# A change to a kernel

A Trainium2 kernel in raw Bass. Each change is traced through the code before it is run; then its result is given, and at the end why.

## The inputs

From the reference program:

~~~python
kernel_name = 'mk_dlrm_tower_d1_rec_r8_4526d2'
~~~

The reference program's inputs, by name, type and shape:

~~~text
dense_ctx: float32 [512, 16]
ids: int32 [512, 32]
tbl_0: float32 [1250, 32]
tbl_1: float32 [1250, 32]
tbl_2: float32 [1250, 32]
tbl_3: float32 [125000, 32]
tbl_4: float32 [12500, 32]
tbl_5: float32 [1250, 32]
tbl_6: float32 [1000, 32]
tbl_7: float32 [12500, 32]
tbl_8: float32 [1250, 32]
tbl_9: float32 [1000, 32]
tbl_10: float32 [1250, 32]
tbl_11: float32 [125000, 32]
tbl_12: float32 [125000, 32]
tbl_13: float32 [1250, 32]
tbl_14: float32 [1250, 32]
tbl_15: float32 [1000, 32]
tbl_16: float32 [125000, 32]
tbl_17: float32 [125000, 32]
tbl_18: float32 [1250, 32]
tbl_19: float32 [1000, 32]
tbl_20: float32 [1250, 32]
tbl_21: float32 [1000, 32]
tbl_22: float32 [1000, 32]
tbl_23: float32 [12500, 32]
tbl_24: float32 [125000, 32]
tbl_25: float32 [1250, 32]
tbl_26: float32 [12500, 32]
tbl_27: float32 [1250, 32]
tbl_28: float32 [125000, 32]
tbl_29: float32 [1000, 32]
tbl_30: float32 [1000, 32]
tbl_31: float32 [1250, 32]
W_top1: float32 [272, 512]
b_top1: float32 [512]
W_top2: float32 [512, 256]
b_top2: float32 [256]
W_top3: float32 [256, 1]
L0_rec_filter_0: float32 [1, 1024, 128]
L0_rec_filter_1: float32 [1, 4096, 128]
~~~

## The kernel

This version passes the check below. Parts that the changes do not touch are left out, as marked.

~~~python
import concourse.bass as bass
from concourse import mybir
from contextlib import ExitStack
P = 128
BATCH, FIELDS, COLS, FEATS = 512, 32, 32, 128
BT = BATCH // P
J = 4
UPT = COLS // J
UNITS = BT * UPT
W = J * P
REP = P // FIELDS
CHUNKS = (FIELDS // 2) // REP
LAST = CHUNKS
PARTS = [(0, 2), (2, CHUNKS), (LAST, LAST + 1)]
# ... lines 15 to 19 left out
PICK_STEPS = [(g, k) for g, (per, _) in enumerate(PICKS) for k in range(per)]
RING = 4
HB = 4
SPT = FIELDS // HB
STEPS = J * SPT
SUMS = 2
YB = 6
TR = 2 * J
OWNERS = ["SVSVSVSV", "SVSVSVSV"]
# ... lines 29 to 35 stand in the diff
AT_PART, AT_PART_F0 = 5, 6
AT_HI5, AT_LO5, AT_HI, AT_LO, AT_Z1 = 10, 12, 20, 22, 23
AT_TRANSPOSE, AT_EVACUATE, AT_COPY = 17, 17, 0
# ... lines 39 to 44 stand in the diff
MAC0, SCALED0, SUMS0, FINISHED0 = YB * HB, YB * SUMS, TR, 1
def steps_of(who, q):
    if q < 0:
        return -sum(OWNER[i % STEPS] == who for i in range(q + 1, 0))
    return sum(OWNER[i % STEPS] == who for i in range(q + 1))
MACS_PU = HB * steps_of("V", STEPS - 1)
SCALED_PU = SUMS * steps_of("S", STEPS - 1)
def tree(n):
    sizes = []
    while n > 2:
        sizes.append((n, n // 2))
# ... lines 56 to 59 left out
def bank_before(q):
    n = UPT * STEPS
    return q - YB if q >= YB else max(x for x in range(n - YB, n) if x % YB == q) - n
def tower(nc, ids, tables, w1a, w1b, w1s, f1, eye, dense_t, wt1, bt1, wt2, bt2, wt3, out):
# ... lines 64 to 67 left out
    with ctx:
        def sb(name, shape, dt=f32):
            return ctx.enter_context(nc.sbuf_tensor(name, shape, dt))
        def sem(name):
            return ctx.enter_context(nc.semaphore(name))
        ids_all = sb("ids_all", [P, BT, FIELDS], i32)
        rows_tiles = [sb(f"rows{t}", [P, FIELDS, COLS]) for t in range(2)]
        rows = rows_tiles[0]
        x_tiles = [sb(f"x{t}", [P, UPT, J, FIELDS]) for t in range(2)]
        ident = sb("ident", [P, P])
        xt = sb("xt", [P, P])
        xt_dram = nc.dram_tensor("xt_dram", (2 * FIELDS, J, P), f32, kind="Internal").ap()
# ... lines 80 to 86 left out
        zq_hi = sb("zq_hi", [P, W], f32r)
        zq_lo = sb("zq_lo", [P, W], f32r)
        f0q_hi = sb("f0q_hi", [P, FEATS], f32r)
        f0q_lo = sb("f0q_lo", [P, FEATS], f32r)
        f1_hi = sb("f1_hi", [P, FIELDS * FEATS], f32r)
        f1_lo = sb("f1_lo", [P, FIELDS * FEATS], f32r)
        cur_hi = sb("cur_hi", [P, 2, W], f32r)
        cur_lo = sb("cur_lo", [P, 2, W], f32r)
        scaled = sb("scaled", [P, TR, ROWS, FEATS])
        sums = sb("sums", [P, 2, J, FEATS])
        scratch = scaled[:, :, :, :].rearrange("p t r n -> p (t r n)")
        f1_raw = scratch[:, 0:FIELDS * FEATS]
        fa, fb = [scratch[:, (FIELDS + o * CHUNKS) * FEATS:(FIELDS + (o + 1) * CHUNKS) * FEATS]
# ... lines 100 to 102 left out
        x_twice = scratch[:, first:first + J * 2 * FIELDS].rearrange("p (j f) -> p j f", j=J)
        x_turned = (scratch[:, first + J * 2 * FIELDS:first + J * 2 * FIELDS + (CHUNKS + 2) * W]
# ... lines 105 to 109 left out
        for per, fields in PICKS:
            size = len(fields) * per * COLS
            small.append(scratch[0:PV, picks_at:picks_at + size])
            picks_at += size
        n_picked = len(PICKED_FIELDS)
        homes = [b_flat, scratch[:, picks_at:], z[:, :, :].rearrange("p c n -> p (c n)")]
        for (per, fields), home in zip(PICKS, homes):
            size = 3 * len(fields) * per * COLS
            pieces.append(home[0:PV, 0:size // 2].bitcast(bf16).rearrange("p (r s d) -> p r s d", s=3, d=COLS))
        one_hot = scratch[:, TR * ROWS * FEATS - RING * W // 2:].bitcast(bf16).rearrange("p (r n) -> p r n", r=RING)
        diag = f1_lo[:, 0:n_picked * P].rearrange("p (i b) -> p i b", b=P)
# ... lines 121 to 124 left out
        ones = sb("ones", [P, P], f32r)
        row_of = sb("row_of", [P, sum(sorted({per for per, _ in PICKS}))], i32)
        row_of_f = sb("row_of_f", [P, sum(sorted({per for per, _ in PICKS}))])
        z1 = sb("z1", [P, J, P])
# ... lines 129 to 148 stand in the diff
        y_flat = [y[:, :, :].rearrange("p h n -> p (h n)") for y in y_ps]
        order = [(UPT * STEPS - YB + k) % YB for k in range(YB)]
        h1_ps, h2_ps = [[y_flat[bank] for bank in banks]
                        for banks in (order[:MLP1 // P], order[MLP1 // P:])]
# ... lines 153 to 156 left out
        mlp_in = sem("mlp_in")
        dense_cleared = sem("dense_cleared")
        dense_in = sem("dense_in")
# ... lines 160 to 177 left out
        permuted = sem("permuted")
# ... lines 179 to 184 left out
        xt_ready = sem("xt_ready")
        xt_stored = sem("xt_stored")
        a_loaded = sem("a_loaded")
        b_loaded = [sem(f"b{part}_loaded") for part in range(NP)]
# ... lines 189 to 195 left out
        cur_done = sem("cur_done")
# ... lines 197 to 199 left out
        z1_reduced = sem("z1_reduced")
# ... lines 201 to 203 left out
        pool_chain = sem("pool_chain")
        sums_done = sem("sums_done")
        last_sum_done = sem("last_sum_done")
        finished = sem("finished")
# ... lines 208 to 214 stand in the diff
        row_ready = sem("row_ready")
        row_copied = sem("row_copied")
        out_stored = sem("out_stored")
        block = ctx.enter_context(nc.Block())
        def batch_tiles(engine, body):
            for t in range(BT):
                body(t, t == BT - 1)
        ids_ps = [y_flat[g] for g in range(len(PICKS))]
        picked_ps = [y_flat[len(PICKS) + g][:, 0:len(fields) * 3 * COLS].rearrange("p (i s d) -> p i s d", s=3, d=COLS)
                     for g, (_, fields) in enumerate(PICKS)]
        first_of = [sum(len(fields) for _, fields in PICKS[:g]) for g in range(len(PICKS))]
        steps_to = [sum(per for per, _ in PICKS[:g + 1]) for g in range(len(PICKS))]
        def turn(copy, c):
            j0 = x_twice[:, :, 0:FIELDS]
            offset, step = (0, 0) if c < 0 else (FIELDS // 2, 0) if c == LAST else (REP * c, 1)
            src = bass.AP(j0.tensor, j0.offset + offset, [list(j0.ap[0]), [2 * FIELDS, J], [step, REP], [1, FIELDS]])
            return copy(x_turned[:, c + 1, :, :].rearrange("p j (g f) -> p j g f", g=REP), src)
        @block.sync
        def _(sp):
            sp.dma_start(ids_all[:, :, :], ids.rearrange("(t p) f -> p t f", p=P)).then_inc(ids_in, 16)
            sp.dma_start(ident[:, :], eye).then_inc(eye_in, 16)
            for g, (per, fields) in enumerate(PICKS):
                for i, h in enumerate(fields):
                    rows_of = tables[h].rearrange("(p k) d -> p (k d)", k=per)
                    for a, b in ((0, PV_MAIN), (PV_MAIN, PV)):
                        sp.dma_start(small[g][a:b, i * per * COLS:(i + 1) * per * COLS],
                                     rows_of[a:b, :]).then_inc(small_in[g], 16)
            sp.dma_start(fa[:, :, :], w1a).then_inc(f0_in, 16)
            sp.dma_start(fb[:, :, :], w1b).then_inc(f0_in, 16)
            sp.dma_start(f0s[:, :], w1s).then_inc(f0_in, 16)
            sp.dma_start(f1_raw.rearrange("m (h n) -> m h n", n=FEATS),
                         f1.rearrange("(h m) n -> m h n", m=FEATS)).then_inc(f1_in, 16)
            def spread(unit, first=False):
                here, stored, copied, made, loads_done = [v if first else sp.to_reg(v) for v in (
                    unit, unit * 32, unit - 1, unit * NP, unit * (16 * REP) - 16 * REP)]
                if not first:
                    sp.wait_ge(a_loaded, loads_done)
                    for part in range(NP):
                        sp.wait_ge(b_loaded[part], loads_done)
                sp.wait_ge(xt_ready, here)
                for half in range(2):
                    dst = xt_dram[half * FIELDS:(half + 1) * FIELDS, :, :]
                    sp.dma_start(bass.AP(dst.tensor, dst.offset, [[P, J], [W, FIELDS], [1, P]]),
                                 xt[:, :]).then_inc(xt_stored, 16)
                sp.wait_ge(xt_stored, stored)
                if not first:
                    sp.wait_ge(a_copied, copied)
                for g in range(REP):
                    src = xt_dram[0:FIELDS, :, :]
                    sp.dma_start(a_rows[g * FIELDS:(g + 1) * FIELDS, :],
                                 bass.AP(src.tensor, src.offset, [[W, FIELDS], [1, W]])).then_inc(a_loaded, 16)
                if not first:
                    sp.wait_ge(products, made)
                for part, (lo_c, hi_c) in enumerate(PARTS):
                    for g in range(REP):
                        group = slice(g * FIELDS, (g + 1) * FIELDS)
                        from_row = FIELDS // 2 if lo_c == LAST else REP * lo_c + g
                        src = xt_dram[from_row:from_row + FIELDS, :, :]
                        src = bass.AP(src.tensor, src.offset, [[W, FIELDS], [REP * W, hi_c - lo_c], [1, W]])
                        sp.dma_start(b_rows[group, lo_c:hi_c, :], src).then_inc(b_loaded[part], 16)
            spread(1, first=True)
            sp.wait_ge(dense_cleared, 2)
            for g in range(REP):
# ... lines 278 to 291 stand in the diff
        def _(pool):
            def gather(h, t):
                pool.indirect_dma_start(
                    out=rows_tiles[t % 2][:, h, :], out_offset=None, in_=tables[h],
                    in_offset=bass.IndirectOffsetOnAxis(ap=ids_all[:, t, h:h + 1], axis=0)).then_inc(gathered, 16)
            at = 0
            for per in sorted({per for per, _ in PICKS}):
                nc.gpsimd.iota(row_of[:, at:at + per], [[1, per]], base=0, channel_multiplier=per).then_inc(rows_counted, 1)
                at += per
# ... lines 301 to 309 left out
            def lower_part(unit):
                pool.wait_ge(zq_hi_done, unit)
                nc.gpsimd.tensor_tensor(zq_lo[:, :], z[:, 0, :], zq_hi[:, :].bitcast(f32),
                                        ALU.subtract).then_inc(zq_lo_done, 1)
            def add_up(unit, u, pair, tiles=2):
                last_step = (u * J + 2 * pair + tiles) * SPT - 1
                pool.wait_ge(scaled_done, (unit - u) * SCALED_PU + (SCALED0 + SUMS * steps_of("S", last_step)))
                pool.wait_ge(macs, (unit - u) * MACS_PU + (MAC0 + HB * steps_of("V", last_step)))
                first = (u % 2) * J + 2 * pair
                t = scaled[:, first:first + tiles, :, :]
                level = sum(len(x) for x in TREES[:pair])
                for n, half in TREES[pair]:
                    nc.gpsimd.tensor_tensor(t[:, :, 0:half, :], t[:, :, 0:half, :], t[:, :, n - half:n, :],
                                            ALU.add).then_inc(pool_chain, 1)
                    level += 1
                    if pair == 1 and n == TREES[1][0][0] and unit + 2 < UNITS:
                        lower_part(unit + 2)
                    pool.wait_ge(pool_chain, unit * LEVELS_PU + level)
                if pair == 0:
                    pool.wait_ge(finished, unit + 1)
                nc.gpsimd.tensor_tensor(sums[:, u % 2, 2 * pair:2 * pair + tiles, :], t[:, :, 0, :], t[:, :, 1, :],
                                        ALU.add).then_inc(sums_done, tiles)
            lower_part(1)
            def body(t, last):
                per_unit = GATHERS_FIRST if t == 0 else GATHERS
                h = GATHERS_AHEAD if t == 0 else sum(sum(n) for n in GATHERS[EARLY:])
                for u in range(UPT):
                    unit = t * UPT + u
                    if u == EARLY:
                        h = 0
# ... lines 340 to 345 stand in the diff
                                gather(h, to)
                                h += 1
            batch_tiles(pool, body)
        @block.tensor
        def _(pe):
            def transpose(unit, dg, need):
                pe.wait_ge(permuted, need)
                pe.wait_ge(products, unit * NP)
                pe.wait_ge(hi5_done, unit)
                pe.wait_ge(lo5_done, unit)
                nc.tensor.transpose(a_ps[:, 0:P], x_tiles[unit // UPT % 2][:, dg, :, :], ident[:, :]).then_inc(transposed, 1)
            def layer1(unit, c, first=False):
# ... lines 358 to 361 left out
                if c == 0 and not first:
                    pe.wait_ge(f0q_lo_done, 1)
                    pe.wait_ge(zq_hi_done, unit)
                    nc.tensor.matmul(cur_ps[:, :], f0q_hi[:, :], zq_hi[:, :], start=False, stop=False)
                    nc.tensor.matmul(cur_ps[:, :], f0q_lo[:, :], zq_hi[:, :], start=False, stop=False)
                    pe.wait_ge(zq_lo_done, unit)
                    nc.tensor.matmul(cur_ps[:, :], f0q_hi[:, :], zq_lo[:, :], start=False, stop=False)
                elif c < LAST:
                    part = [lo_c <= c < hi_c for lo_c, hi_c in PARTS].index(True)
                    pe.wait_ge(products, unit * NP + part + 1)
                    nc.tensor.matmul(cur_ps[:, :], f0[:, c, :], z[:, c, :],
                                     start=(c == (0 if first else 1)), stop=False)
                else:
                    pe.wait_ge(lo5_done, unit + 1)
                    nc.tensor.matmul(cur_ps[:, :], f0p[:, :], zp[:, :], start=False, stop=True).then_inc(cur_done, 1)
# ... lines 377 to 379 left out
            for g, (per, fields) in enumerate(PICKS):
# ... lines 381 to 383 left out
            for n, (g, k) in enumerate(PICK_STEPS):
# ... lines 385 to 388 left out
                for i in range(len(fields)):
                    last = nc.tensor.matmul(picked_ps[g][:, i, :, :].rearrange("p s d -> p (s d)"),
# ... lines 391 to 394 left out
                last.then_inc(picked, 1)
            pe.wait_ge(eye_in, 16)
            pe.wait_ge(joined, len(PICKS))
            for c in range(-1, CHUNKS + 1):
                by_act = c < CHUNKS - 1
                pe.wait_ge(turned[0] if by_act else turned[1], c + 2 if by_act else c - (CHUNKS - 2))
                dst = a_ps if c < 0 else y_flat[c]
                for j in range(J):
                    last = nc.tensor.transpose(dst[:, j * P:(j + 1) * P], x_turned[:, c + 1, j, :], ident[:, :])
                last.then_inc(first_transposed, 1)
                if c < 0:
                    pe.wait_ge(permuted, 1)
                    nc.tensor.transpose(y_flat[YB - 1][:, 0:P], x_tiles[0][:, 1, :, :], ident[:, :]).then_inc(first_transposed, 1)
# ... lines 408 to 411 left out
            pe.wait_ge(xt_ready, 1)
            pe.wait_ge(f1_split, 1)
            def body(t, last):
                for u in range(UPT):
                    unit = t * UPT + u
                    look, look2 = not (last and u == UPT - 1), not (last and u >= UPT - 2)
                    for q in range(STEPS):
                        j, c = q // SPT, q % SPT
# ... lines 420 to 425 stand in the diff
                            transpose(unit + 2, dg, 2 * ((unit + 2) // UPT) + (3 if first_part else 4))
                        if q == 0:
                            pe.wait_ge(hi_done, unit + 1)
                            pe.wait_ge(lo_done, unit + 1)
# ... lines 430 to 432 left out
                        if OWNER[before % STEPS] == "V":
                            pe.wait_ge(macs, t * (UPT * MACS_PU) + (MAC0 + HB * steps_of("V", before)))
                        else:
                            pe.wait_ge(scaled_done, t * (UPT * SCALED_PU) + (SCALED0 + SUMS * steps_of("S", before)))
                        bank = y_flat[step % YB]
                        cols = slice(c * W, (c + 1) * W)
                        hi = cur_hi[:, u % 2, j * P:(j + 1) * P]
                        lo = cur_lo[:, u % 2, j * P:(j + 1) * P]
                        nc.tensor.matmul(bank, hi, f1_hi[:, cols], start=True, stop=False)
# ... lines 442 to 490 stand in the diff
                act.wait_ge(transposed, unit - 1)
                act.wait_ge(xt_stored, unit * 32 - 32)
                nc.scalar.copy(xt[:, :], a_ps[:, 0:P]).then_inc(xt_ready, 1)
            def copy_a(unit):
                act.wait_ge(a_loaded, unit * (16 * REP))
                nc.scalar.copy(a_ps[:, :], a_rows[:, :]).then_inc(a_copied, 1)
            def upper_part(unit):
                act.wait_ge(products, unit * NP + 1)
                act.wait_ge(cur_done, unit)
                nc.scalar.copy(zq_hi[:, :], z[:, 0, :]).then_inc(zq_hi_done, 1)
            def hi5(unit):
                act.wait_ge(products, unit * NP + NP)
                nc.scalar.copy(zp[:, :], a_ps[:, :]).then_inc(hi5_done, 1)
            def hi(unit, parity):
                act.wait_ge(cur_done, unit + 1)
                nc.scalar.activation(cur_hi[:, parity, :], cur_ps[:, :], ACT.Relu).then_inc(hi_done, 1)
            def permute(a, b, t=0):
                nc.scalar.copy(x_tiles[t % 2][:, a:b, :, :].rearrange("p g j h -> p (g j) h"),
                               rows_tiles[t % 2][:, :, a * J:b * J].rearrange("p h d -> p d h")).then_inc(permuted, 1)
            def copy_low(g):
                act.wait_ge(picked, steps_to[g])
# ... lines 512 to 518 stand in the diff
            act.sem_inc(scaled_done, SCALED0)
            act.wait_ge(rows_counted, len({per for per, _ in PICKS}))
            nc.scalar.copy(row_of_f[:, :], row_of[:, :]).then_inc(picks_ready, 1)
            act.wait_ge(ids_in, 16)
            nc.scalar.copy(ids_f[:, :], ids_all[:, 0, :]).then_inc(picks_ready, 1)
            act.wait_ge(eye_in, 16)
            act.wait_ge(picks_ready, 2)
            for i in range(n_picked // 2):
                h = PICKED_FIELDS[i]
                nc.scalar.mul(diag[:, i, :], ident[:, :], ids_f[:, h:h + 1]).then_inc(diag_done[0], 1)
            for g in range(len(PICKS)):
# ... lines 530 to 532 left out
                for s, src in enumerate((upper, bytes_[:, :, :, 1], bytes_[:, :, :, 0])):
                    nc.scalar.copy(pieces[g][:, :, s, :], src).then_inc(cut, 1)
# ... lines 535 to 537 left out
            nc.scalar.copy(f1_hi[:, :], f1_raw).then_inc(f1_hi_done, 1)
# ... lines 539 to 541 left out
            for half in range(2):
                nc.scalar.copy(x_twice[:, :, half * FIELDS:(half + 1) * FIELDS],
                               rows[:, :, 0:J].rearrange("p h d -> p d h")).then_inc(doubled, 1)
            act.wait_ge(doubled, 2)
            for c in range(-1, CHUNKS - 1):
                if c == 0:
                    permute(1, 2)
                turn(nc.scalar.copy, c).then_inc(turned[0], 1)
                if c == 0:
                    act.wait_ge(first_transposed, 1)
                    nc.scalar.copy(a_first[:, :], a_ps[:, :]).then_inc(first_a, 1)
                    act.wait_ge(first_transposed, 2)
                    nc.scalar.copy(xt[:, :], y_flat[YB - 1][:, 0:P]).then_inc(xt_ready, 1)
# ... lines 555 to 558 left out
            def body(t, last):
                for u in range(UPT):
                    unit = t * UPT + u
                    look, look2 = not (last and u == UPT - 1), not (last and u >= UPT - 2)
                    for q in range(STEPS):
                        j, c = q // SPT, q % SPT
                        step = u * STEPS + q
                        if u == EARLY and not last and q in AT_PERMUTE:
                            half = AT_PERMUTE.index(q)
                            act.wait_ge(gathered, (t + 1) * (16 * FIELDS) + 16 * len(FIRST_GATHERS))
                            act.wait_ge(macs, t * UPT * MACS_PU + MAC0)
                            act.wait_ge(scaled_done, t * UPT * SCALED_PU + SCALED0)
                            permute(half * UPT // 2, (half + 1) * UPT // 2, t + 1)
                        if unit == 0 and q == AT_PERMUTE[0]:
                            permute(EARLY, UPT)
                        if look and q == AT_COPY:
                            copy_a(unit + 1)
                        if look2 and q == AT_EVACUATE:
                            evacuate(unit + 2)
                        if look and q == AT_PART:
# ... lines 579 to 585 stand in the diff
                        if OWNER[q] != "S":
                            continue
                        if c == 0:
                            act.wait_ge(sums_done, unit * J + (j + 1))
                        act.wait_ge(y_ready, t * (UPT * STEPS) + (step + 1))
                        row = HB * OWNER[j * SPT:q].count("S")
                        for r in range(HB):
                            h = c * HB + r
                            mul = nc.scalar.mul(scaled[:, (u % 2) * J + j, row + r, :],
                                                y_ps[step % YB][:, r, :], x_tiles[t % 2][:, u, j, h:h + 1])
# ... lines 596 to 613 stand in the diff
                n = 16 * REP
                lo_c, hi_c = PARTS[part]
                dve.wait_ge(b_loaded[part], unit * n)
                dve.wait_ge(a_copied, unit)
                if lo_c == LAST:
                    nc.vector.tensor_tensor(a_ps[:, :], a_ps[:, :], b_rows[:, LAST, :], ALU.mult).then_inc(products, 1)
                else:
                    a = a_ps[:, :]
# ... lines 622 to 624 left out
            def first_product(c):
                dve.wait_ge(first_a, 1)
                dve.wait_ge(first_transposed, c + 3)
                dst = a_ps[:, :] if c == LAST else z[:, c, :]
                made = nc.vector.tensor_tensor(dst, y_flat[c], a_first[:, :], ALU.mult)
                if any(c == hi_c - 1 for _, hi_c in PARTS):
                    made.then_inc(products, 1)
            def lo5(unit):
                half = slice(P // 2, P)
                dve.wait_ge(hi5_done, unit + 1)
                nc.vector.tensor_tensor(zp[half, :], a_ps[half, :], zp[half, :].bitcast(f32),
                                        ALU.subtract).then_inc(lo5_done, 1)
            def lo(unit, parity):
                dve.wait_ge(hi_done, unit + 1)
                nc.vector.scalar_tensor_tensor(cur_lo[:, parity, :], cur_ps[:, :], 0.0,
                                               cur_hi[:, parity, :].bitcast(f32), ALU.max,
                                               ALU.subtract).then_inc(lo_done, 1)
            def rest_of_dense(n):
                p_, raw, start, width = ((dense_p, dense_raw, 2 * FIELDS, 2 * FIELDS),
                                         (wt1_dp, wt1_d_raw, FIELDS, FIELDS),
                                         (wt1_dp, wt1_d_raw, 3 * FIELDS, FIELDS))[n]
                dve.wait_ge(dense_parted, 2)
                part = slice(start, start + width)
                nc.vector.tensor_tensor(p_[part, :], raw[part, :], p_[part, :].bitcast(f32),
                                        ALU.subtract).then_inc(dense_parted, 1)
            def add_z1(unit, u, t):
                flat = z1[:, :, :].rearrange("p j b -> p (j b)")
                if u == 0:
                    nc.vector.tensor_scalar(flat, cur_ps[:, :], 0.0, None, ALU.max).then_inc(z1_added, 1)
                else:
                    dve.wait_ge(z1_added, unit)
                    nc.vector.scalar_tensor_tensor(flat, cur_ps[:, :], 0.0, flat, ALU.max, ALU.add).then_inc(z1_added, 1)
                if u == UPT - 1:
                    dve.wait_ge(z1_added, unit + 1)
                    nc.vector.tensor_reduce(z1_all[:, bass.ts(t, P)], z1[:, :, :].rearrange("p j b -> p b j"),
                                            AX.X, ALU.add).then_inc(z1_reduced, 1)
            def finish(unit, parity, u, final=False):
# ... lines 662 to 666 left out
                else:
                    dve.wait_ge(finished, (unit + 1) + FINISHED0)
                    nc.vector.scalar_tensor_tensor(z2[:, :, :], sums[:, parity, :, :], 0.0, z2[:, :, :],
                                                   ALU.max, ALU.add).then_inc(finished, 1)
            def reduce_z2(unit, slot):
# ... lines 672 to 678 stand in the diff
            dve.wait_ge(eye_in, 16)
            nc.vector.tensor_scalar(ones[:, :], ident[:, :], 0.0, 1.0, ALU.mult, ALU.add).then_inc(ones_done, 1)
            dve.wait_ge(picks_ready, 2)
            for i in range(n_picked // 2, n_picked):
                h = PICKED_FIELDS[i]
                nc.vector.tensor_scalar(diag[:, i, :], ident[:, :], ids_f[:, h:h + 1], None,
                                        ALU.mult).then_inc(diag_done[1], 1)
            def join(g):
                mine = slice(first_of[g], first_of[g] + len(PICKS[g][1]))
                dve.wait_ge(low_copied, g + 1)
                nc.vector.scalar_tensor_tensor(low_word[:, mine, :], picked_ps[g][:, :, 1, :], 256.0, low[:, mine, :],
                                               ALU.mult, ALU.add).then_inc(low_joined, 1)
                dve.wait_ge(low_joined, g + 1)
                for i, h in enumerate(PICKS[g][1]):
                    done = nc.vector.tensor_tensor(rows[:, h, :].bitcast(i32), picked_ps[g][:, i, 0, :].bitcast(i32),
                                                   low_word[:, first_of[g] + i, :], ALU.bitwise_or)
                done.then_inc(joined, 1)
            widths = sorted({per for per, _ in PICKS})
            for n, (g, k) in enumerate(PICK_STEPS):
                per, fields = PICKS[g]
                size = len(fields) * P
                row = sum(w for w in widths if w < per) + k
# ... lines 701 to 703 left out
                nc.vector.tensor_scalar(one_hot[0:PV, n % RING, 0:size], ids_ps[g][0:PV, 0:size],
                                        row_of_f[0:PV, row:row + 1], None, ALU.is_equal).then_inc(one_hot_done, 1)
                if (g, k) == (1, PICKS[1][0] - 1):
                    dve.wait_ge(f0_in, 48)
                    nc.vector.tensor_tensor(f0[:, :, :], fa[:, :, :], fb[:, :, :], ALU.add).then_inc(f0_folded, 1)
# ... lines 709 to 712 left out
                    for r in (1, 3):
                        part = slice(r * FIELDS, (r + 1) * FIELDS)
                        nc.vector.tensor_tensor(f0p[part, :], f0s[part, :], f0p[part, :].bitcast(f32),
                                                ALU.subtract).then_inc(f0_parted, 1)
# ... lines 717 to 719 left out
            def rest_of_f1(half):
                cols = slice(half * FIELDS * FEATS // 2, (half + 1) * FIELDS * FEATS // 2)
                nc.vector.tensor_tensor(f1_lo[:, cols], f1_raw[:, cols], f1_hi[:, cols].bitcast(f32),
                                        ALU.subtract).then_inc(f1_split, 1)
# ... lines 724 to 732 left out
            def body(t, last):
                for u in range(UPT):
                    unit = t * UPT + u
                    look = not (last and u == UPT - 1)
                    for q in range(STEPS):
                        j, c = q // SPT, q % SPT
                        step = u * STEPS + q
                        if q == AT_FINISH:
                            finish(unit - 1, (u + 1) % 2, (u - 1) % UPT)
                            if u == 0:
                                reduce_z2(unit - 1, t)
                        if look and q in AT_PRODUCT:
                            product(unit + 1, AT_PRODUCT.index(q))
# ... lines 746 to 749 left out
                            nc.vector.tensor_copy(f0q_hi[:, :], f0[:, 0, :]).then_inc(f0q_hi_done, 1)
                        if unit == 0 and q == AT_PART_F0 + 4:
                            dve.wait_ge(f0q_hi_done, 1)
                            nc.vector.tensor_tensor(f0q_lo[:, :], f0[:, 0, :], f0q_hi[:, :].bitcast(f32),
# ... lines 754 to 759 stand in the diff
                            add_z1(unit + 1, (u + 1) % UPT, t)
                        if OWNER[q] != "V":
                            continue
                        start = "V" not in OWNER[j * SPT:q]
                        if start:
                            dve.wait_ge(scaled_done, t * (UPT * SCALED_PU)
                                        + (SCALED0 + SUMS * steps_of("S", u * STEPS + j * SPT - 1) + 1))
                        dve.wait_ge(y_ready, t * (UPT * STEPS) + (step + 1))
                        for r in range(HB):
                            h = c * HB + r
                            a = scaled[:, (u % 2) * J + j, r % SUMS, :]
                            if not (start and r < SUMS):
                                dve.wait_ge(macs, t * (UPT * MACS_PU)
                                            + (MAC0 + HB * steps_of("V", step - 1) + r - SUMS + 1))
                            nc.vector.scalar_tensor_tensor(a, y_ps[step % YB][:, r, :], x_tiles[t % 2][:, u, j, h:h + 1], a,
                                                           ALU.mult, ALU.add).then_inc(macs, 1)
            batch_tiles(dve, body)
            dve.wait_ge(scaled_done, SCALED0 + UNITS * SCALED_PU)
            dve.wait_ge(macs, MAC0 + UNITS * MACS_PU)
            last_rows = scaled[:, TR - 1, :, :].rearrange("p r n -> p n r")
            nc.vector.tensor_reduce(sums[:, (UNITS - 1) % 2, J - 1, :], last_rows, AX.X,
# ... lines 781 to 786 stand in the diff
    from concourse import mybir as _mybir
    from concourse.bass_utils import run_bass_kernel_spmd as _run
    nc = _bacc.Bacc("TRN2", target_bir_lowering=False, num_devices=1)
    arrays = {}
# ... lines 791 to 795 left out
    s = REP * _np.arange(CHUNKS)[None, :, None] + _np.arange(REP)[:, None, None]
# ... lines 797 to 799 left out
    pair_s = _np.tile(i * FIELDS + (i + FIELDS // 2) % FIELDS, REP)
    filter_0 = _np.asarray(inputs["L0_rec_filter_0"])[0]
    args = [
# ... lines 803 to 810 left out
        put("wt1", inputs["W_top1"]),
        put("bt1", _np.asarray(inputs["b_top1"]).reshape(MLP1 // P, P).T),
        put("wt2", inputs["W_top2"]),
        put("bt2", _np.asarray(inputs["b_top2"]).reshape(MLP2 // P, P).T),
        put("wt3", _np.asarray(inputs["W_top3"]).reshape(MLP2 // P, P).T),
    ]
    out = nc.dram_tensor("out", (BATCH, 1), _mybir.dt.float32, kind="ExternalOutput").ap()
# ... lines 818 to 820 left out
~~~

## The check

Each version is built for the chip and then run in the instruction-level simulator with its race detector on. The run must end, and the outputs must be finite and agree with the reference within bounds. A version can fail by a data race, a semaphore race, a deadlock, NaN or inf, wrong values, a read of memory that it has not written, or a refusal by the build. The simulator fills memory that was never written with NaN and refuses most reads of bytes that still belong to an earlier tile.

## Change 1, to the kernel above

~~~diff
--- before.py
+++ after.py
@@ -29,7 +29,7 @@
 OWNER = "".join(OWNERS[j // 2] for j in range(J))
 ROWS = max(o.count("S") for o in OWNERS) * HB
 MLP1, MLP2, DENSE = 512, 256, 16
-Z2_PARTS = [(0, BT - 1), (BT - 1, BT)]
+AHEAD = (BT - 1) * P
 AT_PERMUTE = [5, 12]
 AT_PRODUCT = [2, 5, 8]
 AT_LAYER1 = {9: 1, 11: 2, 13: 3, 16: 0, 18: LAST}
@@ -39,6 +39,9 @@
 AT_FINISH = 30
 AT_DENSE, AT_DENSE_REST = 24, 27
 EARLY = UPT - 2
+WEIGHTS_FROM = (BT - 1) * UPT
+AT_WT2, AT_WT1 = (UNITS - 3, (4, 14)), (UNITS - 2, (24, 28))
+AT_Z1_HI, AT_Z1_LO, AT_Z2T, AT_Z2T_HI, AT_Z2T_LO = 4, 8, 6, 12, 16
 GATHERS = [(2, 4), (2, 2), (2, 2), (2, 2), (2, 2), (2, 0), (2, 2), (2, 2)]
 GATHERS_AHEAD = 10
 GATHERS_FIRST = [(2, 2), (2, 2), (2, 2), (2, 2), (2, 2), (2, 0), (2, 2), (2, 2)]
@@ -129,20 +132,28 @@
         z2 = sb("z2", [P, J, FEATS])
         z1_all = sb("z1_all", [P, BT * P])
         z2_all = sb("z2_all", [P, BT + 1, FEATS])
-        z2_t = sb("z2_t", [P, BATCH])
+        z2_t = sb("z2_t", [P, P])
         dense_raw = sb("dense_raw", [P, BATCH])[:, :]
         wt1_d_raw = sb("wt1_d_raw", [P, MLP1])[:, :]
         dense_p = sb("dense_p", [P, BATCH], f32r)
         wt1_dp = sb("wt1_dp", [P, MLP1], f32r)
-        wt1_sb = sb("wt1_sb", [P, 2, MLP1])
-        wt2_sb = sb("wt2_sb", [P, MLP1 // P, MLP2])
+        wt2_hi = sb("wt2_hi", [P, MLP1 // P, MLP2], f32r)
+        wt2_lo = sb("wt2_lo", [P, MLP1 // P, MLP2], f32r)
+        wt1_hi = sb("wt1_hi", [P, 2, MLP1], f32r)
+        wt1_lo = [sb(f"wt1_lo{k}", [P, MLP1], f32r) for k in range(2)]
+        wt1_raw = rows_tiles[0][:, :, :].rearrange("p (k h) d -> p k (h d)", k=2)
+        wt2_raw = rows_tiles[1][:, :, :].rearrange("p (k h) d -> p k (h d)", k=MLP1 // P)
+        z1_hi, z1_lo = cur_hi[:, 0, :], cur_lo[:, 0, :]
+        z2t_hi, z2t_lo = [part[:, 0:AHEAD] for part in (zq_hi, zq_lo)]
         wt3_sb = sb("wt3_sb", [P, MLP2 // P])
-        bt1_sb = sb("bt1_sb", [P, MLP1 // P])
         bt2_sb = sb("bt2_sb", [P, MLP2 // P])
-        h1_size, h2_size = MLP1 // P * BATCH, MLP2 // P * BATCH
-        h1 = scratch[:, 0:h1_size].rearrange("p (k b) -> p k b", b=BATCH)
-        h2 = scratch[:, h1_size:h1_size + h2_size].rearrange("p (k b) -> p k b", b=BATCH)
-        y_row = scratch[0:1, h1_size + h2_size:h1_size + h2_size + BATCH]
+        h1_hi, h1_lo = [part[:, 0:MLP1 // P * AHEAD].rearrange("p (k b) -> p k b", b=AHEAD) for part in (f1_hi, f1_lo)]
+        at, late = 0, []
+        for blocks, width in ((MLP1 // P, P), (MLP1 // P, P), (MLP1 // P, P), (MLP2 // P, AHEAD), (MLP2 // P, P)):
+            late.append(scratch[:, at:at + blocks * width].rearrange("p (k b) -> p k b", b=width))
+            at += blocks * width
+        h1_part, h1_sum, h1_last, h2_ahead, h2_last = late
+        y_row = scratch[0:1, at:at + BATCH]
         y_ps = [ctx.enter_context(nc.psum_tensor(f"y_ps{i}", [P, HB, FEATS], f32)) for i in range(YB)]
         cur_ps = ctx.enter_context(nc.psum_tensor("cur_ps", [P, W], f32))
         a_ps = ctx.enter_context(nc.psum_tensor("a_ps", [P, W], f32))
@@ -208,7 +219,21 @@
         z2_reduced = sem("z2_reduced")
         z2t_ready = sem("z2t_ready")
         z2t_copied = sem("z2t_copied")
+        z2t_hi_done = sem("z2t_hi_done")
+        z2t_lo_done = sem("z2t_lo_done")
+        z1_hi_done = sem("z1_hi_done")
+        z1_lo_done = sem("z1_lo_done")
+        wt_in = sem("wt_in")
+        wt1_hi_done = sem("wt1_hi_done")
+        wt1_lo_done = sem("wt1_lo_done")
+        wt2_hi_done = sem("wt2_hi_done")
+        wt2_lo_done = sem("wt2_lo_done")
         h1_ready = sem("h1_ready")
+        h1_hi_done = sem("h1_hi_done")
+        h1_lo_done = sem("h1_lo_done")
+        h1_last_ready = sem("h1_last_ready")
+        h1_part_done = sem("h1_part_done")
+        h1_added = sem("h1_added")
         h1_done = sem("h1_done")
         h2_ready = sem("h2_ready")
         h2_done = sem("h2_done")
@@ -278,14 +303,20 @@
                 part = slice(g * FIELDS, g * FIELDS + DENSE)
                 sp.dma_start(dense_raw[part, :], dense_t).then_inc(dense_in, 16)
                 sp.dma_start(wt1_d_raw[part, :], wt1[2 * P:2 * P + DENSE, :]).then_inc(dense_in, 16)
-            sp.dma_start(wt1_sb[:, :, :], wt1[0:2 * P, :].rearrange("(k p) n -> p k n", p=P)).then_inc(mlp_in, 16)
-            sp.dma_start(wt2_sb[:, :, :], wt2.rearrange("(k p) n -> p k n", p=P)).then_inc(mlp_in, 16)
             sp.dma_start(wt3_sb[:, :], wt3).then_inc(mlp_in, 16)
-            sp.dma_start(bt1_sb[:, :], bt1).then_inc(mlp_in, 16)
             sp.dma_start(bt2_sb[:, :], bt2).then_inc(mlp_in, 16)
-            with sp.Fori(2, UNITS) as unit:
+            with sp.Fori(2, WEIGHTS_FROM) as unit:
                 spread(unit)
-            sp.wait_ge(row_copied, 1)
+            sp.wait_ge(permuted, 2 * BT + 2)
+            for g in range(2):
+                row = g * FIELDS + DENSE
+                sp.dma_start(wt1_d_raw[row:row + 1, :], bt1.rearrange("p (o m) -> o m p", o=1),
+                             allow_slow_non_contiguous=True).then_inc(dense_in, 16)
+            sp.dma_start(wt1_raw, wt1[0:2 * P, :].rearrange("(k p) n -> p k n", p=P)).then_inc(wt_in, 16)
+            sp.dma_start(wt2_raw, wt2.rearrange("(k p) n -> p k n", p=P)).then_inc(wt_in, 16)
+            with sp.Fori(WEIGHTS_FROM, UNITS) as unit:
+                spread(unit)
+            sp.wait_ge(row_copied, 2)
             sp.dma_start(out.rearrange("b o -> o b"), y_row).then_inc(out_stored, 16)
             sp.wait_ge(out_stored, 16)
         @block.gpsimd
@@ -340,6 +371,16 @@
                     to = t + 2 if u >= EARLY else t + 1
                     for pair in range(2):
                         add_up(unit, u, pair, tiles=1 if last and u == UPT - 1 and pair == 1 else 2)
+                        if last and pair == 1 and unit == AT_WT2[0]:
+                            pool.wait_ge(wt2_hi_done, 2)
+                            nc.gpsimd.tensor_tensor(wt2_lo[:, :, :], wt2_raw, wt2_hi[:, :, :].bitcast(f32),
+                                                    ALU.subtract).then_inc(wt2_lo_done, 1)
+                        if last and pair == 1 and unit == AT_WT1[0]:
+                            pool.wait_ge(wt1_hi_done, 2)
+                            pool.wait_ge(cur_done, UNITS)
+                            for k in range(2):
+                                nc.gpsimd.tensor_tensor(wt1_lo[k][:, :], wt1_raw[:, k, :], wt1_hi[:, k, :].bitcast(f32),
+                                                        ALU.subtract).then_inc(wt1_lo_done, 1)
                         if to < BT:
                             for _ in range(per_unit[u][pair]):
                                 pool.wait_ge(permuted, 2 * to + 2 if to > 1 else 3)
@@ -420,6 +461,11 @@
                         step = u * STEPS + q
                         if look and q in AT_LAYER1:
                             layer1(unit + 1, AT_LAYER1[q])
+                        if unit == UNITS - 1 and q == AT_Z2T:
+                            pe.wait_ge(z2_reduced, BT)
+                            for i in range(BT - 1):
+                                last_z2t = nc.tensor.transpose(a_ps[:, i * P:(i + 1) * P], z2_all[:, i + 1, :], ident[:, :])
+                            last_z2t.then_inc(z2t_ready, 1)
                         if look2 and q == AT_TRANSPOSE:
                             dg = (u + 2) % UPT
                             first_part = dg < (EARLY if unit + 2 < UPT else UPT // 2)
@@ -442,49 +488,58 @@
                         nc.tensor.matmul(bank, hi, f1_lo[:, cols], start=False, stop=False)
                         nc.tensor.matmul(bank, lo, f1_hi[:, cols], start=False, stop=True).then_inc(y_ready, 1)
             batch_tiles(pe, body)
-            pe.wait_ge(mlp_in, 16 * 5)
             pe.wait_ge(dense_parted, 5)
-            pe.wait_ge(z1_reduced, BT)
-            pe.wait_ge(xt_ready, UNITS - 1)
-            def transpose_z2(part):
-                lo_t, hi_t = Z2_PARTS[part]
-                pe.wait_ge(z2_reduced, hi_t + 1)
-                if part > 0:
-                    pe.wait_ge(z2t_copied, part)
-                for t in range(lo_t, hi_t):
-                    last = nc.tensor.transpose(a_ps[:, t * P:(t + 1) * P], z2_all[:, t + 1, :], ident[:, :])
-                last.then_inc(z2t_ready, 1)
-            transpose_z2(0)
+            pe.wait_ge(z1_lo_done, 1)
+            pe.wait_ge(wt1_lo_done, 2)
+            pe.wait_ge(z2t_lo_done, 1)
+            ahead, rest = slice(0, AHEAD), slice(AHEAD, BATCH)
             for m in range(MLP1 // P):
                 cols = slice(m * P, (m + 1) * P)
                 pe.wait_ge(macs, (BT - 1) * UPT * MACS_PU + MAC0 + HB * steps_of("V", UPT * STEPS - YB + m))
                 pe.wait_ge(scaled_done, (BT - 1) * UPT * SCALED_PU + SCALED0
                            + SUMS * steps_of("S", UPT * STEPS - YB + m))
-                nc.tensor.matmul(h1_ps[m], wt1_sb[:, 0, cols], z1_all[:, :], start=True, stop=False)
+                nc.tensor.matmul(h1_ps[m], wt1_hi[:, 0, cols], z1_hi, start=True, stop=False)
+                nc.tensor.matmul(h1_ps[m], wt1_lo[0][:, cols], z1_hi, start=False, stop=False)
+                nc.tensor.matmul(h1_ps[m], wt1_hi[:, 0, cols], z1_lo, start=False, stop=False)
                 nc.tensor.matmul(h1_ps[m], wt1_dp[:, cols], dense_p[:, :], start=False, stop=False)
-            for part, (lo_t, hi_t) in enumerate(Z2_PARTS):
-                b = slice(lo_t * P, hi_t * P)
-                if part > 0:
-                    transpose_z2(part)
-                pe.wait_ge(z2t_copied, part + 1)
-                for m in range(MLP1 // P):
-                    last = nc.tensor.matmul(h1_ps[m][:, b], wt1_sb[:, 1, m * P:(m + 1) * P], z2_t[:, b],
-                                            start=False, stop=(part == 1))
-                    if part == 1:
-                        last.then_inc(h1_ready, 1)
+                nc.tensor.matmul(h1_ps[m][:, ahead], wt1_hi[:, 1, cols], z2t_hi, start=False, stop=False)
+                nc.tensor.matmul(h1_ps[m][:, ahead], wt1_lo[1][:, cols], z2t_hi, start=False, stop=False)
+                nc.tensor.matmul(h1_ps[m][:, ahead], wt1_hi[:, 1, cols], z2t_lo, start=False, stop=True).then_inc(h1_ready, 1)
             pe.wait_ge(macs, MAC0 + UNITS * MACS_PU)
             pe.wait_ge(scaled_done, SCALED0 + UNITS * SCALED_PU)
+            pe.wait_ge(wt2_lo_done, 1)
+            for m in range(MLP2 // P):
+                cols = slice(m * P, (m + 1) * P)
+                for k in range(MLP1 // P):
+                    pe.wait_ge(h1_hi_done, k + 1)
+                    nc.tensor.matmul(h2_ps[m][:, ahead], wt2_hi[:, k, cols], h1_hi[:, k, :], start=(k == 0), stop=False)
+                    nc.tensor.matmul(h2_ps[m][:, ahead], wt2_lo[:, k, cols], h1_hi[:, k, :], start=False, stop=False)
+                if m == 0:
+                    pe.wait_ge(z2_reduced, BT + 1)
+                    nc.tensor.transpose(a_ps[:, rest], z2_all[:, BT, :], ident[:, :]).then_inc(z2t_ready, 1)
+            pe.wait_ge(z2t_copied, 1)
+            for m in range(MLP1 // P):
+                done = nc.tensor.matmul(a_ps[:, m * P:(m + 1) * P], wt1_raw[:, 1, m * P:(m + 1) * P], z2_t[:, :],
+                                        start=(m == 0), stop=(m == MLP1 // P - 1))
+            done.then_inc(h1_last_ready, 1)
+            for m in range(MLP2 // P):
+                for k in range(MLP1 // P):
+                    pe.wait_ge(h1_lo_done, k + 1)
+                    done = nc.tensor.matmul(h2_ps[m][:, ahead], wt2_hi[:, k, m * P:(m + 1) * P], h1_lo[:, k, :],
+                                            start=False, stop=(k == MLP1 // P - 1))
+                done.then_inc(h2_ready, 1)
             for m in range(MLP2 // P):
                 for k in range(MLP1 // P):
                     pe.wait_ge(h1_done, k + 1)
-                    last = nc.tensor.matmul(h2_ps[m], wt2_sb[:, k, m * P:(m + 1) * P], h1[:, k, :],
+                    done = nc.tensor.matmul(h1_ps[m][:, 0:P], wt2_raw[:, k, m * P:(m + 1) * P], h1_last[:, k, :],
                                             start=(k == 0), stop=(k == MLP1 // P - 1))
-                last.then_inc(h2_ready, 1)
-            for k in range(MLP2 // P):
-                pe.wait_ge(h2_done, k + 1)
-                last = nc.tensor.matmul(cur_ps[0:1, :], wt3_sb[:, k:k + 1], h2[:, k, :],
-                                        start=(k == 0), stop=(k == MLP2 // P - 1))
-            last.then_inc(row_ready, 1)
+                done.then_inc(h2_ready, 1)
+            pe.wait_ge(mlp_in, 16 * 2)
+            for part, (dst, h2) in enumerate(((cur_ps[0:1, ahead], h2_ahead), (a_ps[0:1, 0:P], h2_last))):
+                for k in range(MLP2 // P):
+                    pe.wait_ge(h2_done, part * (MLP2 // P) + k + 1)
+                    done = nc.tensor.matmul(dst, wt3_sb[:, k:k + 1], h2[:, k, :], start=(k == 0), stop=(k == MLP2 // P - 1))
+                done.then_inc(row_ready, 1)
         @block.scalar
         def _(act):
             def evacuate(unit):
@@ -512,7 +567,7 @@
                 nc.scalar.copy(low[:, first_of[g]:first_of[g] + len(PICKS[g][1]), :],
                                picked_ps[g][:, :, 2, :]).then_inc(low_copied, 1)
             def part_dense():
-                act.wait_ge(dense_in, 16 * 2 * REP)
+                act.wait_ge(dense_in, 16 * 2 * REP + 16 * 2)
                 nc.scalar.copy(dense_p[:, :], dense_raw).then_inc(dense_parted, 1)
                 nc.scalar.copy(wt1_dp[:, :], wt1_d_raw).then_inc(dense_parted, 1)
             act.preload_act_table(ACT.Relu)
@@ -579,7 +634,21 @@
                             upper_part(unit + 1)
                         if look and q == AT_HI5:
                             hi5(unit + 1)
-                        if unit == 1 and q == AT_DENSE:
+                        if unit == AT_WT2[0] and q in AT_WT2[1]:
+                            blocks = slice(2 * AT_WT2[1].index(q), 2 * AT_WT2[1].index(q) + 2)
+                            act.wait_ge(wt_in, 16 * 2)
+                            nc.scalar.copy(wt2_hi[:, blocks, :], wt2_raw[:, blocks, :]).then_inc(wt2_hi_done, 1)
+                        if unit == AT_WT1[0] and q in AT_WT1[1]:
+                            k = AT_WT1[1].index(q)
+                            act.wait_ge(wt_in, 16 * 2)
+                            nc.scalar.copy(wt1_hi[:, k, :], wt1_raw[:, k, :]).then_inc(wt1_hi_done, 1)
+                        if unit == UNITS - 1 and q == AT_Z1_HI:
+                            act.wait_ge(z1_reduced, BT)
+                            nc.scalar.copy(z1_hi, z1_all[:, :]).then_inc(z1_hi_done, 1)
+                        if unit == UNITS - 1 and q == AT_Z2T_HI:
+                            act.wait_ge(z2t_ready, 1)
+                            nc.scalar.copy(z2t_hi, a_ps[:, 0:AHEAD]).then_inc(z2t_hi_done, 1)
+                        if unit == WEIGHTS_FROM + 1 and q == AT_DENSE:
                             part_dense()
                         if look and q == AT_HI:
                             hi(unit + 1, (u + 1) % 2)
@@ -596,18 +665,27 @@
                             if (r + 1) % (HB // SUMS) == 0:
                                 mul.then_inc(scaled_done, 1)
             batch_tiles(act, body)
-            for part, (lo_t, hi_t) in enumerate(Z2_PARTS):
-                b = slice(lo_t * P, hi_t * P)
-                act.wait_ge(z2t_ready, part + 1)
-                nc.scalar.copy(z2_t[:, b], a_ps[:, b]).then_inc(z2t_copied, 1)
+            ahead, rest = slice(0, AHEAD), slice(AHEAD, BATCH)
             for m in range(MLP1 // P):
                 act.wait_ge(h1_ready, m + 1)
-                nc.scalar.activation(h1[:, m, :], h1_ps[m], ACT.Relu, bias=bt1_sb[:, m:m + 1]).then_inc(h1_done, 1)
+                nc.scalar.activation(h1_hi[:, m, :], h1_ps[m][:, ahead], ACT.Relu).then_inc(h1_hi_done, 1)
+                nc.scalar.copy(h1_part[:, m, :], h1_ps[m][:, rest]).then_inc(h1_part_done, 1)
+            act.wait_ge(z2t_ready, 2)
+            nc.scalar.copy(z2_t[:, :], a_ps[:, rest]).then_inc(z2t_copied, 1)
+            for m in range(MLP1 // P):
+                act.wait_ge(h1_added, m + 1)
+                nc.scalar.activation(h1_last[:, m, :], h1_sum[:, m, :], ACT.Relu).then_inc(h1_done, 1)
+            act.wait_ge(mlp_in, 16 * 2)
             for m in range(MLP2 // P):
                 act.wait_ge(h2_ready, m + 1)
-                nc.scalar.activation(h2[:, m, :], h2_ps[m], ACT.Relu, bias=bt2_sb[:, m:m + 1]).then_inc(h2_done, 1)
+                nc.scalar.activation(h2_ahead[:, m, :], h2_ps[m][:, ahead], ACT.Relu, bias=bt2_sb[:, m:m + 1]).then_inc(h2_done, 1)
+            for m in range(MLP2 // P):
+                act.wait_ge(h2_ready, MLP2 // P + m + 1)
+                nc.scalar.activation(h2_last[:, m, :], h1_ps[m][:, 0:P], ACT.Relu, bias=bt2_sb[:, m:m + 1]).then_inc(h2_done, 1)
             act.wait_ge(row_ready, 1)
-            nc.scalar.copy(y_row, cur_ps[0:1, :]).then_inc(row_copied, 1)
+            nc.scalar.copy(y_row[:, ahead], cur_ps[0:1, ahead]).then_inc(row_copied, 1)
+            act.wait_ge(row_ready, 2)
+            nc.scalar.copy(y_row[:, rest], a_ps[0:1, 0:P]).then_inc(row_copied, 1)
         @block.vector
         def _(dve):
             def product(unit, part):
@@ -672,7 +750,7 @@
                 dve.wait_ge(finished, (unit + 1) + (FINISHED0 + 1))
                 nc.vector.tensor_reduce(z2_all[:, slot, :], z2[:, :, :].rearrange("p j n -> p n j"),
                                         AX.X, ALU.add).then_inc(z2_reduced, 1)
-            nc.vector.memset(dense_raw, 0.0).then_inc(dense_cleared, 1)
+            nc.vector.memset(dense_raw, 1.0).then_inc(dense_cleared, 1)
             nc.vector.memset(wt1_d_raw, 0.0).then_inc(dense_cleared, 1)
             dve.sem_inc(macs, MAC0)
             nc.vector.memset(z2[:, :, :], 0.0).then_inc(finished, FINISHED0)
@@ -754,6 +832,13 @@
                                                     ALU.subtract).then_inc(f0q_lo_done, 1)
                         if last and u in (2, 3, 4) and q == AT_DENSE_REST:
                             rest_of_dense(u - 2)
+                        if unit == UNITS - 1 and q == AT_Z1_LO:
+                            dve.wait_ge(z1_hi_done, 1)
+                            nc.vector.tensor_tensor(z1_lo, z1_all[:, :], z1_hi.bitcast(f32), ALU.subtract).then_inc(z1_lo_done, 1)
+                        if unit == UNITS - 1 and q == AT_Z2T_LO:
+                            dve.wait_ge(z2t_hi_done, 1)
+                            nc.vector.tensor_tensor(z2t_lo, a_ps[:, 0:AHEAD], z2t_hi.bitcast(f32),
+                                                    ALU.subtract).then_inc(z2t_lo_done, 1)
                         if look and q == AT_LO:
                             lo(unit + 1, (u + 1) % 2)
                         if look and q == AT_Z1:
@@ -781,6 +866,15 @@
                                     ALU.add).then_inc(last_sum_done, 1)
             finish(UNITS - 1, (UNITS - 1) % 2, UPT - 1, final=True)
             reduce_z2(UNITS - 1, BT)
+            for m in range(MLP1 // P):
+                dve.wait_ge(h1_hi_done, m + 1)
+                nc.vector.scalar_tensor_tensor(h1_lo[:, m, :], h1_ps[m][:, 0:AHEAD], 0.0, h1_hi[:, m, :].bitcast(f32),
+                                               ALU.max, ALU.subtract).then_inc(h1_lo_done, 1)
+            dve.wait_ge(h1_last_ready, 1)
+            for m in range(MLP1 // P):
+                dve.wait_ge(h1_part_done, m + 1)
+                nc.vector.tensor_tensor(h1_sum[:, m, :], a_ps[:, m * P:(m + 1) * P], h1_part[:, m, :],
+                                        ALU.add).then_inc(h1_added, 1)
 def kernel(**inputs):
     import numpy as _np
     import concourse.bacc as _bacc
~~~

### Trace

1. Hunks in order.
 - Constants: `AHEAD` = 384, `WEIGHTS_FROM` = 24, AT_WT2 = unit 29 (q 4, 14), AT_WT1 = unit 30 (q 24, 28), unit-31 slots 4, 8, 6, 12, 16.
 - Buffers: `wt1_sb`, `wt2_sb`, `bt1_sb` go and `z2_t` shrinks. `wt*_hi`/`wt*_lo` are new. Raw weights alias the `rows` tiles, z1 parts alias `cur_*[:, 0]`, z2t parts alias `zq_*`, h1 parts alias `f1_*`, and five late blocks sit in `scratch`.
 - New semaphores.
 - SP: weights load between two `spread` loops; bt1 goes into rows 16 and 48 of `wt1_d_raw`.
 - Pool: `wt2_lo`, `wt1_lo`.
 - PE: early z2 transposes and a new tail in f32r parts, with tile 3 split off.
 - ACT: weight and z parts, `part_dense` at unit 25, new tail.
 - DVE: memset 1.0, z1/z2t lower parts, h1_lo and h1_sum.

2. Space. Added: 4096 + 4096 + 4096 + 2 × 2048 = 16384 B per partition. Removed: 8192 + 16 + 1536. Net is about 6.6 KB. The printed allocations plus plausible sizes for the unseen ones come to roughly 194 KB, against about 208 KiB that the Trainium skill's SBUF page calls usable. Some allocations are left out, so no exact total can be formed.

3. Can the weight DMA overwrite live rows? `permuted` is 4 for tile 0 (the transpose need is 3 or 4) and rises by 2 per tile, so tile 3 ends at 10 = `2 * BT + 2`. Each permute waited on `gathered`, and the last comes at unit 22, q 12. rows0 (tile 2) and rows1 (tile 3) are then dead, and `to < BT` stops further gathers. SP waits there after spread(23); spread(24) needs `xt_ready` 24, evacuated at unit 22, q 17. No cycle. Shapes: 16·32 = 512 and 8·32 = 256 match MLP1 and MLP2.

4. Bias. `dense_raw` is 1.0 outside the 16 dense rows, `wt1_d_raw` is 0 there except rows 16 and 48. Groups are dense-hi with wt-hi (0–31), dense-hi with wt-lo (32–63), then dense-lo. The lower part of 1.0 is 0, so the bias enters once as hi + lo. The source order `o m p` gives m·128 + p, as the column layout needs. The DMA's unequal ranks have a precedent: `xt[:, :]` to a three-dim AP. `dense_in` reaches 128 + 32, exactly the awaited total, before unit 25's `part_dense`; the DVE remainders follow at units 26–28.

5. z1 parts. `cur_hi[:, 0]` holds unit 30's operand. ACT at unit 31, q 4 has already waited `y_ready` for q 2, so every unit-30 matmul is complete. `z1_reduced` reaches 4 in unit 30. DVE writes `cur_lo[:, 0]` after `z1_hi_done`, ordered through the same chain.

6. z2t parts. `z2_reduced` counts slots 0..3 by unit 24, q 30; slots 1..3 are tiles 0..2. PE writes `a_ps` at unit 31, q 6; its own earlier `lo5_done` wait of 32 for layer1(31) means ACT and DVE have left that bank. `zq_hi`/`zq_lo` were last read for layer1(31) in unit 30, before the `y_ready` ACT holds at q 12. DVE follows `z2t_hi_done`; the PE tail waits `z2t_lo_done`.

7. Pool. `wt2_hi_done` 2 comes from unit 29; pair 1 of unit 29 needs later ACT work anyway. `cur_done` 32 is met at unit 30, q 18, which needs `zq_lo_done` 31, issued inside add_up(29), before `wt2_lo`. No deadlock.

8. Late scratch. Sizes: 3·512 + 768 + 256 + 512 = 3072 elements, inside scaled slots 0–1 (2048 each). Unit 31 uses slots 4–7. Does add_up(30) still touch 0–1? ACT's first write there follows `h1_ready`, behind PE's `wt1_lo_done` 2, and Pool issues `wt1_lo` after add_up(30). Each Pool core takes its instructions in order and completion joins all eight cores, so slots 0–3 are finished.

9. Banks. 250 % 6 = 4, so h1 takes banks 4, 5, 0, 1 (steps 250–253) and h2 takes 2, 3. PE waits for each bank's owner, then for all macs and scaled before h2. f1_hi and f1_lo are overwritten only after `h1_ready`, behind all step matmuls in PE order.

10. Tail chain. ACT makes all four h1_hi and h1_part with no further dependency. DVE finishes tile 3 (`z2_reduced` 5), then makes h1_lo. PE transposes, ACT raises `z2t_copied`, PE raises `h1_last_ready`, DVE `h1_added`, ACT `h1_done`, PE the last h2. It closes without a cycle. `h1_ps[0..1]` is rewritten after `h1_lo_done` 4 and `h1_done` (hence h1_part read). `a_ps[0:1]` follows h2_last, hence h1_added 4.

11. PSUM flags. In `a_ps`, `start=(m == 0)` clears the whole bank's written bits; m = 1..3 write fresh columns and so overwrite, as the Trainium skill's PSUM page describes. The last matmul of each bank, with `stop=True`, covers only `ahead`, and the `rest` columns are read too, but the old kernel likewise read columns 0:384 when its `stop=True` matmul covered only 384:512.

12. Does anything collide on reads? After `h1_hi_done`, ACT's `h1_part` reads `h1_ps[m][:, rest]` while DVE's `h1_lo` may read `h1_ps[m][:, 0:AHEAD]`: same bank, nothing between them. The Trainium skill counts ACT-read with DVE-read on one bank × quadrant as a collision on silicon. Both only read, on disjoint columns, so no value depends on their order; a detector of conflicting accesses would need to model read ports to object. This stays open as a risk.

13. Arithmetic. Tiles 0–2: hi·hi + lo·hi + hi·lo for z1, z2 and h1. Tile 3: h1_part + fp32 z2 term, Relu, fp32 wt2. `bt2` is applied after `mlp_in` 32, its two remaining DMAs. DVE operands take at most one PSUM input; Pool touches SBUF only. Output waits `row_copied` 2.

14. Weighing. No deadlock, stale read or wrong sum was found. The riskiest new access is the ACT/DVE read pair on an h1 bank, which no line orders; next are the aliased writes into `cur_hi` and `rows`, closed by the `y_ready` wait and `sp.wait_ge(permuted, 2 * BT + 2)`. The forecast is a pass, with a bank-conflict report as the main alternative.

Verdict before the run: it passes the check (chance of passing: 73 in 100).

### Result

The version failed with a data race.

~~~text
PsumBankConflict: PSUM bank conflict (core 0): DVE READ(y_ps4) and the earlier Activation READ(y_ps4) both use PSUM bank 4, partitions 0-31, and nothing orders them: the earlier instruction is Activation instruction #2253 and engine DVE is only synchronized with Activation instructions through #2252.
Prior Instruction I-9627 : ACT TensorCopy out=[dt.float32@scaled_set:[[16384, 128], [1, 128]]] in=[dt.float32@y_ps4_set+384:[[512, 128], [1, 128]]]  update:S[h1_part_done]++1
Current Instruction I-14876 : DVE TensorScalarPtr wait:S[h1_hi_done]>=1 out=[dt.float32r@f1_lo_set:[[4096, 128], [1, 384]]] in=[dt.float32@y_ps4_set:[[512, 128], [1, 384]], 0, dt.float32@f1_hi_set:[[4096, 128], [1, 384]]] op0=AluOpType.max reverse0=False op1=AluOpType.subtract reverse1=False apply_transpose=False is_tensor_scalar_addr=False is_scalar_tensor_tensor=True is_tensor_tensor_scan=False negate_second_output=False  update:S[h1_lo_done]++1
~~~

## Trying a fix

Step 12 found this: DVE's `h1_lo` read of `y_ps4` waits `h1_hi_done` 1, covering Activation only through #2252, not the `h1_part` copy, #2253. DVE must wait for that copy; `h1_part_done`, already counted per block, supplies it for all four banks.

~~~diff
--- before.py
+++ after.py
@@ -869,4 +869,5 @@
             for m in range(MLP1 // P):
                 dve.wait_ge(h1_hi_done, m + 1)
+                dve.wait_ge(h1_part_done, m + 1)
                 nc.vector.scalar_tensor_tensor(h1_lo[:, m, :], h1_ps[m][:, 0:AHEAD], 0.0, h1_hi[:, m, :].bitcast(f32),
                                                ALU.max, ALU.subtract).then_inc(h1_lo_done, 1)
~~~

Each `h1_lo` read now starts after both ACT reads of its bank. ACT's loop needs only `h1_ready`, so the added wait closes no cycle; the count reaches 4, as the later loop expects. Among the parts left to run for the first time are the tile 3 sums in `a_ps`, the reuse of `h1_ps[0..1]` and the final row. Their waits appear to form a complete chain, so a second hidden fault is the smaller chance. Chance of passing: 88 in 100.

The patched version passed the check.

The run confirms the added wait: the bank conflict is gone, and the tail, including tile 3's sums and the final row, passes the check; the patched version was not run on a chip. The line cures the fault. It gives up only the overlap of `h1_lo` with the `h1_part` copy on the same bank, and keeps the whole change.

## Why change 1 failed

The rule that decides the case is on the Trainium skill's PSUM page: two engines may not use one bank and quadrant at once, reads included. Before the change only ACT read the `h1_ps` banks in the tail, through one activation per block, so no two engines' reads of a bank had to be ordered there. On a chip the page reports `PSUM_COLLISION` and mostly wrong read data when such reads overlap, disjoint columns included.

The trace in hindsight. Step 12 found the right pair and the skill's rule against it. It then set the rule aside because "Both only read, on disjoint columns". Its inference "so no value depends on their order" is false by that page, since overlapping reads mostly return wrong data. It also expected the detector to pass two reads, though it left the risk open. The check counts such a pair as a data race, and the skill page names ScalarE-read with VectorE-read.

The printed code settled the order beforehand. In the failing version DVE awaits `h1_part_done` only in the later loop, after `dve.wait_ge(h1_last_ready, 1)`, so when DVE reads a bank for `h1_lo`, no wait before that read covers the ACT copy out of the same bank.

Step 14 therefore ranked a found, unordered bank pair as a mere alternative to a pass. Steps 2, 8 and 9 recount correctly: 16384 bytes added against 9744 removed, 3072 elements in the five late blocks and `y_row` together, and banks 4, 5, 0, 1 for h1.

To carry over. When a change lets two engines access one PSUM bank in the same 32-partition quadrant, check that the waits order every such access of one engine against those of the other, here the last ACT read of the bank and not just the first; disjoint columns and read-only use do not exempt the pair.
